# A change to a kernel

A Trainium2 kernel in Tile for eight cores. Each change is traced through the code before it is run; then its result is given, and at the end why.

## The inputs

From the reference program:

~~~python
kernel_name = 'mk_hybrid_d1_jaxref_r8_28cec6'
~~~

The reference program's inputs, by name, type and shape, before any split over the cores:

~~~text
L0_attn_a_x: bfloat16 [4, 512, 256]
L0_attn_a_w_y: bfloat16 [256, 256]
L0_attn_a_b_y: bfloat16 [256]
L0_attn_a_w_x: bfloat16 [256, 256]
L0_attn_a_b_x: bfloat16 [256]
L0_attn_a_conv_w: bfloat16 [4, 256]
L0_attn_a_conv_b: bfloat16 [256]
L0_attn_a_a_param: bfloat16 [256]
L0_attn_a_w_ig: bfloat16 [256, 256]
L0_attn_a_b_ig: bfloat16 [256]
L0_attn_a_w_ag: bfloat16 [256, 256]
L0_attn_a_b_ag: bfloat16 [256]
L0_attn_a_w_out: bfloat16 [256, 256]
L0_attn_a_b_out: bfloat16 [256]
L0_attn_b_wq: bfloat16 [256, 256]
L0_attn_b_wk: bfloat16 [256, 256]
L0_attn_b_wv: bfloat16 [256, 256]
L0_attn_b_tau: bfloat16 [1]
L0_attn_b_nu: bfloat16 [1]
L0_ffn_gate_w: bfloat16 [16, 256]
L0_ffn_w1: bfloat16 [16, 256, 176]
L0_ffn_w2: bfloat16 [16, 176, 256]
L0_ffn_sw1: bfloat16 [1, 256, 176]
L0_ffn_sw2: bfloat16 [1, 176, 256]
~~~

## The kernel

This version passes the check below. Parts that the changes do not touch are left out, as marked.

~~~python
from concourse import mybir, bass
from concourse.libnrt import (
    PhysicalAddress,
    get_dma_mask_from_physical,
    logical_to_physical_core_id,
    TRN2_NUM_CORES_PER_NODE as NODE,
)
from concourse.masks import make_identity
ACT = mybir.ActivationFunctionType
ALU = mybir.AluOpType
AX = mybir.AxisListType
F32 = mybir.dt.float32
BF = mybir.dt.bfloat16
ALL = [list(range(8))]
EPS = 1e-5
def input_shard_spec():
    return {
        "L0_attn_a_x": (("core_a", "core_b"), "hbm", None),
        "L0_attn_b_wq": ("hbm", None),
        "L0_attn_b_wk": ("hbm", None),
        "L0_attn_b_wv": ("hbm", None),
    }
_PHYS = {}
def _phys(node_id):
    if node_id not in _PHYS:
        _PHYS[node_id] = [logical_to_physical_core_id(l, node_id, trn_type="TRN2") for l in range(NODE)]
    return _PHYS[node_id]
def arms(tc):
    for arm in tc.SwitchCoreId([mybir.EngineType.Pool], n=2 * NODE):
        phys = _phys(arm.node_id_4 & 1)
        l = phys.index(arm.pa.phys)
        first = l - l % 8
        yield l % 8, arm.pa.phys, phys[first:first + 8]
def mask_of(src, dst, n, taken=0):
    free = get_dma_mask_from_physical(src, dst) & ~taken
    es = [e for e in range(16) if free >> e & 1][:n]
    assert len(es) == n
    return sum(1 << e for e in es)
def transfer(out, in_, dst, mask, sem):
    pa = PhysicalAddress.from_phys(dst)
    return bass.RemoteDMATransfer(
        dma_engine_mask=mask,
        srcs=[in_],
        dsts=[bass.Dst(out, rid=pa.rid, pnc=pa.pnc, write_sem=sem)],
    )
def kernel(tc, ins, outs):
    nc = tc.nc
    A = lambda n: ins["L0_attn_a_" + n]
    B = lambda n: ins["L0_attn_b_" + n]
    Fn = lambda n: ins["L0_ffn_" + n]
    out = outs[0]
    V, S, G, T = nc.vector, nc.scalar, nc.gpsimd, nc.tensor
    import contextlib
    with contextlib.ExitStack() as es:
        cst = es.enter_context(tc.sbuf_pool(name="cst", bufs=1))
        wk_ = es.enter_context(tc.sbuf_pool(name="wrk", bufs=2))
        ET = mybir.EngineType
# ... lines 58 to 60 left out
        def one(k, name, dt=F32):
            return ps1.tile([128, 512 if dt == F32 else 1024], dt, tag="b%d" % k, name=name)
        def tl(shape, dt, name):
            return cst.tile(shape, dt, name=name)
        def big(name="big"):
            return ps.tile([128, 1024], F32, tag="big", name=name)
        def sm(name="sm"):
            return ps.tile([128, 512], F32, tag="sm", name=name)
        def smb(name="smb"):
            return ps.tile([128, 1024], BF, tag="sm", name=name)
        def accs(name="acc"):
            return [psa.tile([128, 512], F32, tag="acc%d" % b, name=name + str(b)) for b in range(2)]
        V_ = lambda ap: ap.rearrange("p (q c) -> p c q", c=2)
# ... lines 74 to 79 left out
        def ldvec(i, n):
            nc.sync.dma_start(out=vecs[:, i, :], in_=A(n)[:].rearrange("(p c) -> p c", c=2))
# ... lines 82 to 99 left out
        tn = tl([128, 2], BF, "tn")
# ... lines 101 to 104 left out
        wo = tl([128, 2, 256], BF, "wo")
# ... lines 106 to 115 left out
        for q in range(2):
            nc.sync.dma_start(out=w1[:, 8 * q:8 * q + 8], in_=w1d[8 * q:8 * q + 8].rearrange("e (p c) h -> p e c h", c=2))
        nc.sync.dma_start(out=w1[:, 16], in_=Fn("sw1")[0].rearrange("(p c) h -> p c h", c=2))
        w2 = tl([128, 24, 256], BF, "w2")
        w2d = Fn("w2")
        nc.sync.dma_start(out=w2[:, 22, :], in_=Fn("sw2")[0, 0:128, :])
        nc.sync.dma_start(out=w2[0:48, 23, :], in_=Fn("sw2")[0, 128:176, :])
        for g in range(4):
            for q in range(4):
                nc.sync.dma_start(out=w2[32 * q:32 * q + 32, 5 * g:5 * g + 5, :], in_=w2d[4 * g + q, 0:160, :].rearrange("(c r) d -> r c d", r=32))
        for q in range(8):
            nc.sync.dma_start(out=w2[16 * q:16 * q + 16, 20:22, :], in_=w2d[:, 160:176, :].rearrange("(i q) p d -> q p i d", q=8)[q])
        fin = [tl([128, 8, 256], BF, "fin%d" % b) for b in range(2)]
        for b in range(2):
            nc.sync.dma_start(out=fin[b][:], in_=A("x")[0].rearrange("(p b) d -> p b d", p=128)[:, b].unsqueeze(1).to_broadcast([128, 8, 256]))
        S.preload_act_table_set("natural_log_exp_and_others")
        wrm = tl([128, 512], BF, "wrm")
        V.memset(wrm[:], 0.0)
        hsrc = tl([128, 2], F32, "hsrc")
        V.memset(hsrc[:, 0:1], 1.0)
        V.memset(hsrc[:, 1:2], 0.0)
        epst = tl([128, 1], F32, "epst")
        V.memset(epst[:], EPS)
        one23 = tl([128, 1], F32, "one23")
        V.memset(one23[:], 1.0 + 2.0 ** -23)
        lnh = tl([128, 1], F32, "lnh")
        V.memset(lnh[:], float(-0.6931471805599453))
        tiny = tl([128, 1], F32, "tiny")
        V.memset(tiny[:], 2.0 ** -63)
        e8 = tl([128, 1], F32, "e8")
        V.memset(e8[:], 1e-8)
        z256 = tl([128, 256], F32, "z256")
        V.memset(z256[:], 0.0)
        hsnd = tl([128, 2, 2], F32, "hsnd")
        V.memset(hsnd[:, 1], 0.0)
        hal = tl([128, 2, 2, 3], BF, "hal")
        V.memset(hal[:, 1], 0.0)
        gs8 = tl([128, 2, 8], F32, "gs8")
        V.memset(gs8[:, :, 4:8], -9.0)
        ident = tl([128, 128], BF, "ident")
        make_identity(nc, ident[:])
        def warm(n, rhs=None, early=True):
            wps = one(1, "wps") if early else sm("wps")
            for _ in range(n):
                r = wrm[:] if rhs is None else rhs
                T.matmul(out=wps[:, 0:r.shape[1]], lhsT=wrm[:, 0:128], rhs=r, start=True, stop=True)
        warm(9)
        hm = tl([128, 1], F32, "hm")
        with tc.collective(replica_groups=ALL, shared_outs=[hm[:]], sems=1, alternate_barrier_sems=True) as cc:
            for r, me, chip in arms(tc):
                cc.remote_dma_fused([transfer(hm[:], hsrc[:, r % 2:r % 2 + 1], chip[r ^ 1], mask_of(me, chip[r ^ 1], 4), cc.sems[0].sem)])
            mrow = tl([5, 256], BF, "mrow")
            G.memset(mrow[:], 1.0)
            G.affine_select(out=mrow[:, 0:3], in_=mrow[:, 0:3], pattern=[[1, 3]], compare_op=ALU.is_ge, fill=0.0, base=-3, channel_multiplier=1)
            ones = tl([1, 128], BF, "ones")
            G.memset(ones[:], 1.0)
            cc.wait_inc(cc.sems[0], 4, acquire=[hm[:]])
        row = lambda x, b: x[b] if isinstance(x, list) else x[:, b, :]
        def stats2(xin, st, mv):
            for b in range(2):
                V.bn_stats(out=st[:, b, :], in_=row(xin, b))
            for b in range(2):
                V.bn_aggr(out=mv[:, b, :], in_=st[:, b, :])
        def stats(xin, b, st, mv):
            V.bn_stats(out=st[:, b, :], in_=xin[:, b, :])
            V.bn_aggr(out=mv[:, b, :], in_=st[:, b, :])
        def rstd(mv, rs, sl):
            S.activation(out=rs[:, sl], in_=mv[:, sl, 1], func=ACT.Ln, bias=epst[:])
            S.activation(out=rs[:, sl], in_=rs[:, sl], func=ACT.Exp, scale=-0.5)
        def center(xin, xn, mv, rs, b):
            V.tensor_scalar(out=xn[:, b, :], in0=row(xin, b), scalar1=mv[:, b, 0:1], scalar2=rs[:, b:b + 1], op0=ALU.subtract, op1=ALU.mult)
        def lnt():
            return (wk_.tile([128, 2, 6], F32, name="st"), wk_.tile([128, 2, 2], F32, name="mv"),
                    wk_.tile([128, 2], F32, name="rs"), wk_.tile([128, 2, 256], BF, name="xn"))
        def transpose_b(xn, pt, b):
            for c in range(2):
                T.transpose(out=pt[:, c * 256 + b * 128:c * 256 + (b + 1) * 128], in_=V_(xn[:, b, :])[:, c], identity=ident[:])
# ... lines 193 to 198 left out
        S.activation(out=spa[:], in_=ap_, func=ACT.Abs)
        S.activation(out=spa[:], in_=spa[:], func=ACT.Exp, scale=-1.0)
        S.activation(out=spa[:], in_=spa[:], func=ACT.Ln, bias=1.0)
        S.preload_act_table_set("gelu_and_others")
        wk = [tl([128, 2, 256], BF, "wk%d" % k) for k in range(4)]
        def wkk(k):
            V.tensor_tensor(out=wk[k][:], in0=wx[:], in1=cwb[:, k:k + 1, :].to_broadcast([128, 2, 256]), op=ALU.mult)
# ... lines 206 to 208 left out
        pt = one(0, "pt", BF)
        transpose_b(xn, pt, 1)
        transpose_b(xn, pt, 0)
        wkk(3)
        V.tensor_copy(out=hal[:, 0], in_=ptv(pt)[:, :, 1, 125:128])
        hin = tl([128, 2, 3], BF, "hin")
        with tc.collective(replica_groups=ALL, shared_outs=[hin[:]], sems=1, alternate_barrier_sems=True) as cc:
            for r, me, chip in arms(tc):
                cc.remote_dma_fused([transfer(hin[:], hal[:, r % 2], chip[r ^ 1], mask_of(me, chip[r ^ 1], 4), cc.sems[0].sem)])
            G.tensor_tensor(out=brow[0:4, :], in0=cw4[:], in1=bxb[:], op=ALU.mult)
            G.tensor_scalar(out=mrow[:, 0:3], in0=mrow[:, 0:3], scalar1=hm[0:5, 0:1], scalar2=None, op0=ALU.max)
            cc.wait_inc(cc.sems[0], 4, acquire=[hin[:]])
        tri = tl([128, 128], BF, "tri")
        G.memset(tri[:], 1.0)
        G.affine_select(out=tri[:], in_=tri[:], pattern=[[1, 128]], compare_op=ALU.is_ge, fill=0.0, base=0, channel_multiplier=-1)
        qkv = tl([128, 4, 24, 32], BF, "qkv")
        G.memset(qkv[:, :, :, 16:32], 0.0)
        G.memset(qkv[:, :, 8:16, 16:18], 1.0)
        G.memset(qkv[:, :, 16:24, 16], 1.0)
        SGN = lambda: G.tensor_scalar(out=qkv[:, :, 0:8, 16], in0=qkv[:, :, 8:16, 16], scalar1=sgn[:, 0:1], scalar2=None, op0=ALU.mult)
        cbx = tl([128, 2, 4, 32], BF, "cbx")
        G.memset(cbx[:], 0.0)
        w1p = tl([128, 2, 22, 128], BF, "w1p")
        def pack(copy, g, cs=(0, 1)):
            for c in cs:
                copy(out=w1p[:, c, 5 * g:5 * g + 5, :].rearrange("p k (q r) -> p k q r", r=32), in_=w1[:, 4 * g:4 * g + 4, c, 0:160].rearrange("p q (k r) -> p k q r", r=32))
        pack(G.tensor_copy, 0)
        pack(G.tensor_copy, 1)
        pack(G.tensor_copy, 2, (0,))
        py = [one(4 + m, "py%d" % m) for m in range(2)]
        pc = [one(2 + m, "pc%d" % m) for m in range(2)]
        def tap(m, k):
            for c in range(2):
                T.matmul(out=pc[m][:, 0:256], lhsT=V_(wk[k][:, c, :])[:, m], rhs=xT[c][:, k:k + 256], start=(k == 3 and c == 0), stop=False)
# ... lines 243 to 249 left out
        V.tensor_copy(out=byf[:], in_=vecs[:, 3, :])
# ... lines 251 to 262 left out
        hb = tl([128, 2, 2], F32, "hb")
        V.tensor_scalar(out=hb[:], in0=vecs[:, 1:3, :], scalar1=0.5, scalar2=None, op0=ALU.mult)
        V.tensor_scalar(out=spm[:], in0=ap_, scalar1=0.0, scalar2=None, op0=ALU.max)
        V.tensor_tensor(out=c2[:], in0=spa[:], in1=spm[:], op=ALU.add)
        V.tensor_scalar(out=c2[:], in0=c2[:], scalar1=-4.0, scalar2=None, op0=ALU.mult)
        cv = tl([128, 2, 256], BF, "cv")
        for m in range(2):
            for k in (2, 1, 0):
                tap(m, k)
            T.matmul(out=pc[m][:, 0:256], lhsT=V_(brow[:])[:, m], rhs=mrow[:], start=False, stop=True)
            if m == 0:
                tnf = tl([128, 2], F32, "tnf")
                ntau = tl([128, 1], F32, "ntau")
                V.tensor_copy(out=tnf[:], in_=tn[:])
                V.tensor_scalar(out=ntau[:], in0=tnf[:, 0:1], scalar1=-1.0, scalar2=None, op0=ALU.mult)
                V.tensor_tensor(out=ntau[:], in0=ntau[:], in1=tnf[:, 0:1], op=ALU.min)
                sgn = tl([128, 1], F32, "sgn")
                V.tensor_scalar(out=sgn[:], in0=tnf[:, 0:1], scalar1=0.0, scalar2=None, op0=ALU.is_ge)
                V.tensor_scalar(out=sgn[:], in0=sgn[:], scalar1=-2.0, scalar2=1.0, op0=ALU.mult, op1=ALU.add)
                wide = tl([1, 1], mybir.dt.int32, "wide")
                V.tensor_scalar(out=wide[:], in0=ntau[0:1, :], scalar1=-32.0, scalar2=None, op0=ALU.is_lt)
            V.tensor_copy(out=cv[:, m], in_=pc[m][:, 0:256])
        _, wv = nc.values_load_multi_w_load_instructions(wide[0:1, 0:1], min_val=0, max_val=1, skip_runtime_bounds_check_because="the DVE wrote a comparison")
        wv = wv[0]
        th = tl([128, 2, 256], F32, "th")
        tx = tl([128, 2, 256], F32, "tx")
        pa = [[one(0, "pa00"), one(4, "pa01")], [one(5, "pa10"), one(6, "pa11")]]
        def gate(g, m):
            w = (wag, wig)[g]
            for c in range(2):
                T.matmul(out=pa[g][m][:, 0:256], lhsT=V_(w[:, c, :])[:, m], rhs=cv[:, c, :], start=c == 0, stop=c == 1)
        SGN()
        warm(3, wk[0][:, 0, :])
        a = tl([128, 2, 256], F32, "a")
        a2 = tl([128, 2, 256], F32, "a2")
        mu = tl([128, 2, 256], F32, "mu")
        nx = tl([128, 2, 256], F32, "nx")
        hh = tl([128, 2, 256], F32, "hh")
        ca = tl([128, 2, 256], F32, "ca")
        hy = tl([128, 2, 256], BF, "hy")
        cy = tl([128, 2, 256], BF, "cy")
        for m in range(2):
            gate(0, m)
            S.activation(out=th[:, m, :], in_=pa[0][m][:, 0:256], func=ACT.Tanh, bias=hb[:, 0, m:m + 1], scale=0.5)
        for m in range(2):
            S.activation(out=a[:, m, :], in_=th[:, m, :], func=ACT.Exp, bias=c2[:, m:m + 1], scale=c2[:, m:m + 1])
            V.scalar_tensor_tensor(out=a2[:, m, 0:1], in0=a[:, m, 0:1], scalar=hm[:, 0:1], in1=a[:, m, 0:1], op0=ALU.mult, op1=ALU.mult)
            V.tensor_tensor(out=a2[:, m, 1:256], in0=a[:, m, 1:256], in1=a[:, m, 1:256], op=ALU.mult)
        for m in range(2):
            gate(1, m)
            S.activation(out=tx[:, m, :], in_=pa[1][m][:, 0:256], func=ACT.Tanh, bias=hb[:, 1, m:m + 1], scale=0.5)
            V.scalar_tensor_tensor(out=nx[:, m], in0=tx[:, m], scalar=1.0, in1=cv[:, m], op0=ALU.add, op1=ALU.mult)
        S.preload_act_table_set("natural_log_exp_and_others")
        for m in range(2):
            V.tensor_tensor_scan(out=ca[:, m, :], data0=a[:, m, :], data1=z256[:], initial=1.0, op0=ALU.mult, op1=ALU.add)
        V.tensor_tensor(out=cy[:], in0=ca[:], in1=yg[:], op=ALU.mult)
        for m in range(2):
            S.activation(out=mu[:, m], in_=a2[:, m], func=ACT.Ln, bias=one23[:], scale=-1.0)
            S.activation(out=mu[:, m], in_=mu[:, m], func=ACT.Exp, scale=0.5, bias=lnh[:])
            V.tensor_tensor(out=nx[:, m], in0=nx[:, m], in1=mu[:, m], op=ALU.mult)
            V.tensor_tensor_scan(out=hh[:, m, :], data0=a[:, m, :], data1=nx[:, m, :], initial=0.0, op0=ALU.mult, op1=ALU.add)
        V.tensor_copy(out=hsnd[:, 0], in_=hh[:, :, 255])
        h0 = tl([128, 2], F32, "h0")
        with tc.collective(replica_groups=ALL, shared_outs=[h0[:]], sems=1, alternate_barrier_sems=True) as cc:
            for r, me, chip in arms(tc):
                cc.remote_dma_fused([transfer(h0[:], hsnd[:, r % 2], chip[r ^ 1], mask_of(me, chip[r ^ 1], 4), cc.sems[0].sem)])
            cc.wait_inc(cc.sems[0], 4, acquire=[h0[:]])
        V.tensor_tensor(out=hy[:, 0], in0=hh[:, 0], in1=yg[:, 0], op=ALU.mult)
        V.tensor_tensor(out=hy[:, 1], in0=hh[:, 1], in1=yg[:, 1], op=ALU.mult)
        wo2 = tl([128, 2, 256], BF, "wo2")
        for c in range(2):
            V.tensor_scalar(out=wo2[:, c, :], in0=wo[:, c, :], scalar1=h0[:, c:c + 1], scalar2=None, op0=ALU.mult)
        gwT = tl([128, 2, 16], BF, "gwT")
        wT = tl([128, 2, 384], BF, "wT")
        pg = one(2, "pg", BF)
        for c in range(2):
            T.transpose(out=pg[:, c * 16:(c + 1) * 16], in_=V_(gw[:])[:, c], identity=ident[0:16, 0:16])
        pw = one(7, "pw", BF)
        for i in range(3):
            for c in range(2):
                T.transpose(out=pw[:, c * 384 + i * 128:c * 384 + (i + 1) * 128], in_=V_(wqkv[:, i, :])[:, c], identity=ident[:])
        warm(23)
        S.copy(out=gwT[:], in_=pg[:, 0:32].rearrange("p (c e) -> p c e", c=2))
        S.copy(out=wT[:], in_=pw[:, 0:768].rearrange("p (c e) -> p c e", c=2))
        for c in range(2):
            S.copy(out=w1p[:, c, 20:22, :].rearrange("p k (q r) -> p (k q) r", r=16), in_=w1[:, 0:16, c, 160:176])
        pack(S.copy, 2, (1,))
        pack(S.copy, 3)
        x1 = tl([128, 2, 256], F32, "x1")
        es1.close()
        psa = es.enter_context(tc.psum_pool(name="psa", bufs=1))
        es2 = es.enter_context(contextlib.ExitStack())
        ps = es2.enter_context(tc.psum_pool(name="ps", bufs=2))
        po = accs("po")
        for b in range(2):
            o = po[b][:, 0:256]
            T.matmul(out=o, lhsT=ones[:], rhs=bo[:], start=True, stop=False)
            T.matmul(out=o, lhsT=ident[:], rhs=x0[:, b, :], start=False, stop=False)
            for c in range(2):
                T.matmul(out=o, lhsT=hy[:, c, b * 128:(b + 1) * 128], rhs=wo[:, c, :], start=False, stop=False)
        for b in range(2):
            for c in range(2):
                T.matmul(out=po[b][:, 0:256], lhsT=cy[:, c, b * 128:(b + 1) * 128], rhs=wo2[:, c, :], start=False, stop=c == 1)
        warm(14, cy[:, 0, :], False)
        ln = lnt()
        pov = [po[b][:, 0:256] for b in range(2)]
        stats2(pov, ln[0], ln[1])
        MASKS = [[i] * 32 for i in range(4)] + [[4 + 2 * i] * 16 + [5 + 2 * i] * 16 for i in range(2)]
        ORD = [23, 22] + list(range(22))
        def w1chunk(ch, c):
            if ch < 22:
                return w1p[:, c, ch, :]
            return w1[:, 16, c, 0:128] if ch == 22 else w1[:, 16, c, 128:176]
        cbt = tl([128, 6, 256], BF, "cbt")
        hid = tl([128, 24, 256], BF, "hid")
        def moe(xin, ln, emit, idle=lambda: None, post=lambda b: None, lull=(0, 0)):
            st, mv, rs, xn = ln
            rstd(mv, rs, slice(0, 2))
            S.preload_act_table_set("silu_and_others")
            center(xin, xn, mv, rs, 0)
            center(xin, xn, mv, rs, 1)
            xt = wk_.tile([128, 2, 256], BF, name="xt")
            for b in range(2):
                pt = smb("pt")
                transpose_b(xn, pt, b)
                if b == 0:
                    warm(lull[0], xn[:, 0, :], False)
                V.tensor_copy(out=xt[:, :, b * 128:(b + 1) * 128], in_=ptv(pt)[:, :, b])
            warm(lull[1], xn[:, 0, :], False)
            pg = sm("pgate")
# ... lines 393 to 395 left out
            s = wk_.tile([128, 2, 16], F32, name="s")
            S.activation(out=s[:], in_=pg[:, 0:32].rearrange("p (b e) -> p b e", b=2), func=ACT.Tanh, scale=0.5)
            idle()
            def up(q):
                pw = big("pw1")
                for j in range(4):
                    ch = ORD[q * 4 + j]
                    n = 48 if ch == 23 else 128
                    for c in range(2):
                        T.matmul(out=pw[0:n, j * 256:(j + 1) * 256], lhsT=w1chunk(ch, c), rhs=xt[:, c, :], start=c == 0, stop=c == 1)
                if q > 0:
                    S.activation(out=hid[:, q * 4:q * 4 + 4, :], in_=pw[:].rearrange("p (j t) -> p j t", j=4), func=ACT.Silu)
                else:
                    S.activation(out=hid[0:48, 0, :], in_=pw[0:48, 0:256], func=ACT.Silu)
                    S.activation(out=hid[:, 1:4, :], in_=pw[:, 256:1024].rearrange("p (j t) -> p j t", j=3), func=ACT.Silu)
            sv = s[:].rearrange("p b (g i j) -> p (b g) i j", i=2, j=2)
            mx = wk_.tile([128, 8, 2], F32, name="mx")
            sp = wk_.tile([128, 8, 2], F32, name="sp")
            t1 = wk_.tile([128, 8], F32, name="t1")
            t2 = wk_.tile([128, 8], F32, name="t2")
            tp = wk_.tile([128, 2, 16], F32, name="tp")
            g8 = wk_.tile([128, 2, 8], F32, name="g8")
            m8 = wk_.tile([128, 2, 8], F32, name="m8")
            dn = wk_.tile([128, 2], F32, name="dn")
            cbm = wk_.tile([128, 2, 16], F32, name="cbm")
# ... lines 421 to 436 left out
            V.reciprocal(out=dn[:], in_=dn[:])
            dnb = lambda n: dn[:].unsqueeze(2).unsqueeze(3).to_broadcast([128, 2, 4, n])
            V.tensor_tensor(out=cbx[:, :, :, 0:4], in0=cbm[:].rearrange("p b (i q) -> p b q i", q=4), in1=dnb(4), op=ALU.mult)
            for i in range(2):
# ... lines 441 to 444 left out
            for b in range(2):
                T.transpose(out=pct[:, b * 128:(b + 1) * 128], in_=cbx[:, b].rearrange("p q s -> p (q s)"), identity=ident[:])
            ct = wk_.tile([128, 256], BF, name="ct")
            V.tensor_copy(out=ct[:], in_=pct[:, 0:256])
            ac = accs("ac")
            def down(ks, b):
                for k in ks:
                    ch = ORD[k]
                    n = 48 if ch == 23 else 128
                    T.matmul(out=ac[b][:, 0:256], lhsT=hid[0:n, k, b * 128:(b + 1) * 128], rhs=w2[0:n, ch, :], start=k == 0, stop=k == 23)
            def weigh(lo, hi, n):
                for k in range(lo, hi):
                    V.stream_shuffle(out=cbt[:, k, :].bitcast(F32), in_=ct[:].bitcast(F32), mask=MASKS[k])
                w = cbt[:, lo:hi, :] if n == hi - lo else cbt[:, lo:hi, :].to_broadcast([128, n, 256])
                h = hid[:, 2 + 5 * lo:2 + 5 * lo + n, :]
                V.tensor_tensor(out=h, in0=h, in1=w, op=ALU.mult)
            up(4)
            down([0, 1], 0)
            down([0, 1], 1)
            up(5)
            S.preload_act_table_set("natural_log_exp_and_others")
# ... lines 466 to 468 left out
            for g in range(2):
                for b in range(2):
                    down(range(2 + 5 * g, 7 + 5 * g), b)
            down(range(12, 24), 0)
            emit(0, ac[0][:, 0:256])
            down(range(12, 24), 1)
            post(0)
            emit(1, ac[1][:, 0:256])
            post(1)
        x2 = tl([128, 2, 256], F32, "x2")
        l2 = lnt()
        def emit1(b, p):
            V.tensor_tensor(out=x2[:, b, :], in0=p, in1=x1[:, b, :], op=ALU.add)
            stats(x2, b, l2[0], l2[1])
            rstd(l2[1], l2[2], slice(b, b + 1))
            center(x2, l2[3], l2[1], l2[2], b)
        def keep():
            for b in range(2):
                S.copy(out=x1[:, b, :], in_=pov[b])
        xa = []
        def post1(b):
            pt = smb("pt3")
            transpose_b(l2[3], pt, b)
            xt3 = tl([128, 2, 128], BF, "xt3%d" % b)
            S.copy(out=xt3[:], in_=ptv(pt)[:, :, b])
            x_ = tl([128, 2, 2, 128], BF, "xa%d" % b)
            xa.append(x_)
            with tc.collective(replica_groups=ALL, shared_outs=[x_[:]], sems=1, alternate_barrier_sems=True) as cc:
                for r, me, chip in arms(tc):
                    m1 = mask_of(me, chip[r ^ 1], 8)
                    m2 = mask_of(me, me, 8, m1)
                    cc.remote_dma_fused([transfer(x_[:, r % 2], xt3[:], chip[r ^ 1], m1, cc.sems[0].sem),
                                         transfer(x_[:, r % 2], xt3[:], me, m2, cc.sems[0].sem)])
                cc.wait_inc(cc.sems[0], 16, acquire=[x_[:]])
        moe(pov, ln, emit1, keep, post1)
        qkT = tl([128, 4, 512], BF, "qkT")
        pqs, sss = [], []
        pvr = accs("pvr")[0]
        for b in range(2):
            pq = big("pq")
            for hf in range(2):
                for c in range(2):
                    T.matmul(out=pq[:, hf * 512:hf * 512 + 256], lhsT=xa[b][:, hf, c, :], rhs=wT[:, c, 0:256], start=c == 0, stop=c == 1)
            pqs.append(pq[:].rearrange("p (t x) -> p t x", t=2)[:, :, 0:256])
            sss.append(wk_.tile([128, 2, 16], F32, name="ss"))
        for b in range(2):
            for hf in range(2):
                for c in range(2):
                    T.matmul(out=pvr[:, (2 * hf + b) * 128:(2 * hf + b) * 128 + 128], lhsT=xa[b][:, hf, c, :], rhs=wT[:, c, 256:384], start=c == 0, stop=c == 1)
        def invnorm(ss, mid=None, *m):
            S.activation(out=ss, in_=ss, func=ACT.Ln, bias=tiny[:])
            S.activation(out=ss, in_=ss, func=ACT.Exp, scale=0.5)
            if mid is not None:
                mid(*m)
            S.activation(out=ss, in_=ss, func=ACT.Ln, bias=e8[:])
            S.activation(out=ss, in_=ss, func=ACT.Exp, scale=-1.0)
        def square(b):
            sq = wk_.tile([128, 2, 256], F32, name="sq")
            S.activation(out=sq[:], in_=pqs[b], func=ACT.Square)
            V.tensor_reduce(out=sss[b][:].rearrange("p t h -> p (t h)"), in_=sq[:].rearrange("p t (h d) -> p (t h) d", d=16), axis=AX.X, op=ALU.add)
        def scale_qk(b):
            V.tensor_tensor(out=qkv[:, b:4:2, 0:16, 0:16], in0=pqs[b].rearrange("p t (h d) -> p t h d", d=16), in1=sss[b][:].unsqueeze(3).to_broadcast([128, 2, 16, 16]), op=ALU.mult)
        def flip(b):
            qT_ = qkT[:].rearrange("p g (t b x) -> p t g b x", t=2, b=2)
            for i, z in enumerate("qk"):
                pt = smb("pt" + z) if b == 0 else ps.tile([128, 2048], BF, tag="big", name="pt" + z)
                for t in range(2):
                    for g in range(2):
                        T.transpose(out=pt[:, (2 * t + g) * 128:(2 * t + g + 1) * 128], in_=qkv[:, 2 * t + b, (2 * i + g) * 4:(2 * i + g + 1) * 4, :].rearrange("p h d -> p (h d)"), identity=ident[:])
                o, n = qT_[:, :, 2 * i:2 * i + 2, b], pt[:, 0:512].rearrange("p (t g x) -> p t g x", t=2, g=2)
                if i == 0:
                    V.tensor_scalar(out=o, in0=n, scalar1=tnf[:, 0:1], scalar2=None, op0=ALU.mult)
                else:
                    S.copy(out=o, in_=n)
        vsq = tl([128, 32, 16], F32, "vsq")
        vss = tl([128, 32], F32, "vss")
        vr = pvr[:, 0:512].rearrange("p (h d) -> p h d", d=16)
        def scale_v():
            V.tensor_scalar(out=vss[:], in0=vss[:], scalar1=1e-8, scalar2=None, op0=ALU.add)
            V.reciprocal(out=vss[:], in_=vss[:])
            V.tensor_scalar(out=vss[:], in0=vss[:], scalar1=tnf[:, 1:2], scalar2=None, op0=ALU.mult)
            V.tensor_tensor(out=qkv[:, :, 16:24, 0:16], in0=pvr[:, 0:512].rearrange("p (t h d) -> p t h d", t=4, d=16), in1=vss[:].rearrange("p (t h) -> p t h", t=4).unsqueeze(3).to_broadcast([128, 4, 8, 16]), op=ALU.mult)
        square(0)
        invnorm(sss[0][:], square, 1)
        scale_qk(0)
        invnorm(sss[1][:])
        S.activation(out=vsq[:], in_=vr, func=ACT.Square)
        scale_qk(1)
        for b in range(2):
            flip(b)
        V.tensor_reduce(out=vss[:], in_=vsq[:], axis=AX.X, op=ALU.add)
        ms = tl([128, 512], F32, "ms")
        mx = tl([128, 4, 8], F32, "mx")
        with tc.If(wv > 0):
            for tb in range(4):
                n = (tb + 1) * 128
# ... lines 565 to 580 left out
        OFF = [0, 512, 1024, 896]
        pT = tl([128, 8, 1280], BF, "pT")
        att = tl([128, 2, 4, 64], BF, "att")
        rec = tl([128, 4, 8], F32, "rec")
        atr = [tl([128, 2, 2, 64], BF, "atr%d" % g) for g in range(2)]
        x3 = tl([128, 2, 256], F32, "x3")
        def scores(hd, kb, o):
            g, j = hd // 4, hd % 4
            T.matmul(out=o, lhsT=qkT[32 * j:32 * j + 32, 2 + g, kb * 128:(kb + 1) * 128], rhs=qkT[32 * j:32 * j + 32, g, kb * 128:512], start=True, stop=True)
        def probs(s):
            sl = 4 * (s % 2) + 2 * (s // 2)
            A, B_ = sl, sl + 1
# ... lines 593 to 620 left out
        def pvmm(s):
            for t in range(2):
                sl, hd = 4 * (s % 2) + 2 * (s // 2) + t, 4 * (s // 2) + 2 * (s % 2) + t
                for qb in range(4):
                    for kb in range(qb + 1):
                        o = OFF[kb] + (qb - kb) * 128
                        T.matmul(out=pv[qb // 2][:, (qb % 2) * 256 + hd * 32:(qb % 2) * 256 + hd * 32 + 17], lhsT=pT[:, sl, o:o + 128], rhs=qkv[:, kb, 16 + hd, 0:17], start=kb == 0, stop=kb == qb)
        l3 = lnt()
        def send(g):
            pvv = [pv[i][:].rearrange("p (q h d) -> p q h d", q=2, d=32)[:, :, 4 * g:4 * g + 4] for i in range(2)]
            rr = [rec[:, 2 * i:2 * i + 2, 4 * g:4 * g + 4] for i in range(2)]
            for i in range(2):
                V.reciprocal(out=rr[i], in_=pvv[i][:, :, :, 16])
            for i in range(2):
                V.tensor_tensor(out=att[:, g, 2 * i:2 * i + 2].rearrange("p q (h d) -> p q h d", d=16), in0=pvv[i][:, :, :, 0:16], in1=rr[i].unsqueeze(3).to_broadcast([128, 2, 4, 16]), op=ALU.mult)
            with tc.collective(replica_groups=ALL, shared_outs=[atr[g][:]], sems=1, alternate_barrier_sems=True) as cc:
                for r, me, chip in arms(tc):
                    p = r % 2
                    m1 = mask_of(me, chip[r ^ 1], 8)
                    m2 = mask_of(me, me, 8, m1)
                    cc.remote_dma_fused([transfer(atr[g][:, p], att[:, g, 2 * (1 - p):2 * (1 - p) + 2], chip[r ^ 1], m1, cc.sems[0].sem),
                                         transfer(atr[g][:, p], att[:, g, 2 * p:2 * p + 2], me, m2, cc.sems[0].sem)])
                cc.wait_inc(cc.sems[0], 16, acquire=[atr[g][:]])
        st3 = tl([128, 2, 2, 6], F32, "st3")
        def add3(g, b):
            V.tensor_tensor(out=x3[:, b, :].rearrange("p (s c) -> p s c", s=2)[:, :, 64 * g:64 * g + 64], in0=x2[:, b, :].rearrange("p (s c) -> p s c", s=2)[:, :, 64 * g:64 * g + 64],
                            in1=atr[g][:, :, b, :], op=ALU.add)
        def stat3(g, b):
            V.bn_stats(out=st3[:, b, g, :], in_=x3[:, b, :].rearrange("p (s c) -> p s c", s=2)[:, :, 64 * g:64 * g + 64])
# ... lines 650 to 652 left out
        bk = lambda: ps3.tile([128, 512], F32, tag="sb", name="sb")[:]
# ... lines 654 to 664 left out
        stat3(0, 0)
        stat3(0, 1)
        pvmm(3)
        send(1)
        es3.close()
        ps = es.enter_context(tc.psum_pool(name="ps4", bufs=2))
        warm(15, att[:, 1].rearrange("p q c -> p (q c)"), False)
        for b in range(2):
            add3(1, b)
        for b in range(2):
            stat3(1, b)
        for b in range(2):
            V.bn_aggr(out=l3[1][:, b, :], in_=st3[:, b])
        yo = [tl([128, 256], BF, "yo%d" % b) for b in range(2)]
        def emit2(b, p):
            V.tensor_tensor(out=yo[b][:], in0=p, in1=x3[:, b, :], op=ALU.add)
        moe(x3, l3, emit2, lull=(0, 3))
        ov = out[:, :, :].rearrange("b t d -> (b t) d").rearrange("(r k p) d -> p r k d", p=128, k=2)
        with tc.collective(replica_groups=ALL, shared_outs=[fin[0][:], fin[1][:]], sems=2, alternate_barrier_sems=True) as cc:
            for b in range(2):
                for r, me, chip in arms(tc):
                    cc.remote_dma_fused([transfer(fin[b][:, r], yo[b][:], chip[0], mask_of(me, chip[0], 16 if r < 4 else 8), cc.sems[b].sem)])
                for r, me, chip in arms(tc):
                    if r == 0:
                        cc.wait_inc(cc.sems[b], 96, acquire=[fin[b][:]])
                with tc.If(pid == 0):
                    nc.sync.dma_start(out=ov[:, :, b], in_=fin[b][:])
~~~

## The check

Each version is built for the chip and then run in the instruction-level simulator with its race detector on. The run must end, and the outputs must be finite and agree with the reference within bounds. A version can fail by a data race, a semaphore race, a deadlock, NaN or inf, wrong values, a read of memory that it has not written, or a refusal by the build. The simulator fills memory that was never written with NaN and refuses most reads of bytes that still belong to an earlier tile. Tile gives a tile its slot at its first write; tiles of one tag take their slots in the order in which the code first writes them, while other ready work may be reordered; a deadlock over slots is found when the kernel is built. The race detector takes semaphore waits and drains, with what follows from them, as order. Queue order serves between TensorE's matmuls and transposes, except in the row-tile case below; on another engine it does not order a compute instruction's write after an earlier compute instruction's read, whatever the distance. It also counts as data races, when nothing orders them, two engines on one PSUM bank and 32-partition quadrant, reads included; two matmuls from different row tiles of one tiling mode into one bank and quadrant; and two Pool instructions in which different Q7 cores both read or both write the same 16 partitions, the cores being counted from each operand's start partition. A wait on an engine's compute instruction covers its earlier compute instructions. Most reads of SBUF or PSUM bytes last written under another tensor's name are refused, padding included.

## Change 1, to the kernel above

~~~diff
--- before.py
+++ after.py
@@ -125,9 +125,10 @@
                 nc.sync.dma_start(out=w2[32 * q:32 * q + 32, 5 * g:5 * g + 5, :], in_=w2d[4 * g + q, 0:160, :].rearrange("(c r) d -> r c d", r=32))
         for q in range(8):
             nc.sync.dma_start(out=w2[16 * q:16 * q + 16, 20:22, :], in_=w2d[:, 160:176, :].rearrange("(i q) p d -> q p i d", q=8)[q])
-        fin = [tl([128, 8, 256], BF, "fin%d" % b) for b in range(2)]
-        for b in range(2):
-            nc.sync.dma_start(out=fin[b][:], in_=A("x")[0].rearrange("(p b) d -> p b d", p=128)[:, b].unsqueeze(1).to_broadcast([128, 8, 256]))
+        fin = [tl([128, 8, 256], BF, "fin0")] + [tl([128, 8, 128], BF, "fin%d" % i) for i in (1, 2)]
+        for i in range(3):
+            n = 128 if i else 256
+            nc.sync.dma_start(out=fin[i][:], in_=A("x")[0].rearrange("(p b) d -> p b d", p=128)[:, 0, 0:n].unsqueeze(1).to_broadcast([128, 8, n]))
         S.preload_act_table_set("natural_log_exp_and_others")
         wrm = tl([128, 512], BF, "wrm")
         V.memset(wrm[:], 0.0)
@@ -142,8 +143,6 @@
         V.memset(lnh[:], float(-0.6931471805599453))
         tiny = tl([128, 1], F32, "tiny")
         V.memset(tiny[:], 2.0 ** -63)
-        e8 = tl([128, 1], F32, "e8")
-        V.memset(e8[:], 1e-8)
         z256 = tl([128, 256], F32, "z256")
         V.memset(z256[:], 0.0)
         hsnd = tl([128, 2, 2], F32, "hsnd")
@@ -152,6 +151,10 @@
         V.memset(hal[:, 1], 0.0)
         gs8 = tl([128, 2, 8], F32, "gs8")
         V.memset(gs8[:, :, 4:8], -9.0)
+        lne8 = tl([128, 1], F32, "lne8")
+        V.memset(lne8[:], -18.420680743952367)
+        cen = tl([128, 2, 128], BF, "cen")
+        V.memset(cen[:, 1], -1.0 / 256)
         ident = tl([128, 128], BF, "ident")
         make_identity(nc, ident[:])
         def warm(n, rhs=None, early=True):
@@ -270,29 +273,28 @@
             for k in (2, 1, 0):
                 tap(m, k)
             T.matmul(out=pc[m][:, 0:256], lhsT=V_(brow[:])[:, m], rhs=mrow[:], start=False, stop=True)
-            if m == 0:
-                tnf = tl([128, 2], F32, "tnf")
-                ntau = tl([128, 1], F32, "ntau")
-                V.tensor_copy(out=tnf[:], in_=tn[:])
-                V.tensor_scalar(out=ntau[:], in0=tnf[:, 0:1], scalar1=-1.0, scalar2=None, op0=ALU.mult)
-                V.tensor_tensor(out=ntau[:], in0=ntau[:], in1=tnf[:, 0:1], op=ALU.min)
-                sgn = tl([128, 1], F32, "sgn")
-                V.tensor_scalar(out=sgn[:], in0=tnf[:, 0:1], scalar1=0.0, scalar2=None, op0=ALU.is_ge)
-                V.tensor_scalar(out=sgn[:], in0=sgn[:], scalar1=-2.0, scalar2=1.0, op0=ALU.mult, op1=ALU.add)
-                wide = tl([1, 1], mybir.dt.int32, "wide")
-                V.tensor_scalar(out=wide[:], in0=ntau[0:1, :], scalar1=-32.0, scalar2=None, op0=ALU.is_lt)
             V.tensor_copy(out=cv[:, m], in_=pc[m][:, 0:256])
-        _, wv = nc.values_load_multi_w_load_instructions(wide[0:1, 0:1], min_val=0, max_val=1, skip_runtime_bounds_check_because="the DVE wrote a comparison")
-        wv = wv[0]
+        tnf = tl([128, 2], F32, "tnf")
+        ntau = tl([128, 1], F32, "ntau")
+        V.tensor_copy(out=tnf[:], in_=tn[:])
+        V.tensor_scalar(out=ntau[:], in0=tnf[:, 0:1], scalar1=-1.0, scalar2=None, op0=ALU.mult)
+        V.tensor_tensor(out=ntau[:], in0=ntau[:], in1=tnf[:, 0:1], op=ALU.min)
+        sgn = tl([128, 1], F32, "sgn")
+        V.tensor_scalar(out=sgn[:], in0=tnf[:, 0:1], scalar1=0.0, scalar2=None, op0=ALU.is_ge)
+        V.tensor_scalar(out=sgn[:], in0=sgn[:], scalar1=-2.0, scalar2=1.0, op0=ALU.mult, op1=ALU.add)
+        wide = tl([1, 1], mybir.dt.int32, "wide")
+        V.tensor_scalar(out=wide[:], in0=ntau[0:1, :], scalar1=-32.0, scalar2=None, op0=ALU.is_lt)
         th = tl([128, 2, 256], F32, "th")
         tx = tl([128, 2, 256], F32, "tx")
         pa = [[one(0, "pa00"), one(4, "pa01")], [one(5, "pa10"), one(6, "pa11")]]
-        def gate(g, m):
+        def gate(g, m, cs):
             w = (wag, wig)[g]
-            for c in range(2):
+            for c in cs:
                 T.matmul(out=pa[g][m][:, 0:256], lhsT=V_(w[:, c, :])[:, m], rhs=cv[:, c, :], start=c == 0, stop=c == 1)
         SGN()
-        warm(3, wk[0][:, 0, :])
+        for g in range(2):
+            for m in range(2):
+                gate(g, m, (0,))
         a = tl([128, 2, 256], F32, "a")
         a2 = tl([128, 2, 256], F32, "a2")
         mu = tl([128, 2, 256], F32, "mu")
@@ -302,16 +304,18 @@
         hy = tl([128, 2, 256], BF, "hy")
         cy = tl([128, 2, 256], BF, "cy")
         for m in range(2):
-            gate(0, m)
+            gate(0, m, (1,))
             S.activation(out=th[:, m, :], in_=pa[0][m][:, 0:256], func=ACT.Tanh, bias=hb[:, 0, m:m + 1], scale=0.5)
         for m in range(2):
             S.activation(out=a[:, m, :], in_=th[:, m, :], func=ACT.Exp, bias=c2[:, m:m + 1], scale=c2[:, m:m + 1])
             V.scalar_tensor_tensor(out=a2[:, m, 0:1], in0=a[:, m, 0:1], scalar=hm[:, 0:1], in1=a[:, m, 0:1], op0=ALU.mult, op1=ALU.mult)
             V.tensor_tensor(out=a2[:, m, 1:256], in0=a[:, m, 1:256], in1=a[:, m, 1:256], op=ALU.mult)
         for m in range(2):
-            gate(1, m)
+            gate(1, m, (1,))
             S.activation(out=tx[:, m, :], in_=pa[1][m][:, 0:256], func=ACT.Tanh, bias=hb[:, 1, m:m + 1], scale=0.5)
             V.scalar_tensor_tensor(out=nx[:, m], in0=tx[:, m], scalar=1.0, in1=cv[:, m], op0=ALU.add, op1=ALU.mult)
+        _, wv = nc.values_load_multi_w_load_instructions(wide[0:1, 0:1], min_val=0, max_val=1, skip_runtime_bounds_check_because="the DVE wrote a comparison")
+        wv = wv[0]
         S.preload_act_table_set("natural_log_exp_and_others")
         for m in range(2):
             V.tensor_tensor_scan(out=ca[:, m, :], data0=a[:, m, :], data1=z256[:], initial=1.0, op0=ALU.mult, op1=ALU.add)
@@ -329,6 +333,7 @@
             cc.wait_inc(cc.sems[0], 4, acquire=[h0[:]])
         V.tensor_tensor(out=hy[:, 0], in0=hh[:, 0], in1=yg[:, 0], op=ALU.mult)
         V.tensor_tensor(out=hy[:, 1], in0=hh[:, 1], in1=yg[:, 1], op=ALU.mult)
+        pack(G.tensor_copy, 3)
         wo2 = tl([128, 2, 256], BF, "wo2")
         for c in range(2):
             V.tensor_scalar(out=wo2[:, c, :], in0=wo[:, c, :], scalar1=h0[:, c:c + 1], scalar2=None, op0=ALU.mult)
@@ -341,14 +346,21 @@
         for i in range(3):
             for c in range(2):
                 T.transpose(out=pw[:, c * 384 + i * 128:c * 384 + (i + 1) * 128], in_=V_(wqkv[:, i, :])[:, c], identity=ident[:])
-        warm(23)
+        warm(19)
         S.copy(out=gwT[:], in_=pg[:, 0:32].rearrange("p (c e) -> p c e", c=2))
-        S.copy(out=wT[:], in_=pw[:, 0:768].rearrange("p (c e) -> p c e", c=2))
+        wTa = tl([128, 2, 384], BF, "wTa")
+        S.copy(out=wTa[:], in_=pw[:, 0:768].rearrange("p (c e) -> p c e", c=2))
+        pcen = [one(3, "pcen0"), one(5, "pcen1")]
+        for c in range(2):
+            for k in range(2):
+                T.matmul(out=pcen[c][:, 0:384], lhsT=cen[:, (c + k) % 2], rhs=wTa[:, k, :], start=k == 0, stop=k == 1)
         for c in range(2):
             S.copy(out=w1p[:, c, 20:22, :].rearrange("p k (q r) -> p (k q) r", r=16), in_=w1[:, 0:16, c, 160:176])
         pack(S.copy, 2, (1,))
-        pack(S.copy, 3)
+        for c in range(2):
+            S.copy(out=wT[:, c, :], in_=pcen[c][:, 0:384])
         x1 = tl([128, 2, 256], F32, "x1")
+        G.tensor_scalar(out=cen[:, 0], in0=ident[:], scalar1=-1.0 / 256, scalar2=None, op0=ALU.add)
         es1.close()
         psa = es.enter_context(tc.psum_pool(name="psa", bufs=1))
         es2 = es.enter_context(contextlib.ExitStack())
@@ -358,8 +370,9 @@
             o = po[b][:, 0:256]
             T.matmul(out=o, lhsT=ones[:], rhs=bo[:], start=True, stop=False)
             T.matmul(out=o, lhsT=ident[:], rhs=x0[:, b, :], start=False, stop=False)
-            for c in range(2):
-                T.matmul(out=o, lhsT=hy[:, c, b * 128:(b + 1) * 128], rhs=wo[:, c, :], start=False, stop=False)
+        for c in range(2):
+            for b in range(2):
+                T.matmul(out=po[b][:, 0:256], lhsT=hy[:, c, b * 128:(b + 1) * 128], rhs=wo[:, c, :], start=False, stop=False)
         for b in range(2):
             for c in range(2):
                 T.matmul(out=po[b][:, 0:256], lhsT=cy[:, c, b * 128:(b + 1) * 128], rhs=wo2[:, c, :], start=False, stop=c == 1)
@@ -375,7 +388,7 @@
             return w1[:, 16, c, 0:128] if ch == 22 else w1[:, 16, c, 128:176]
         cbt = tl([128, 6, 256], BF, "cbt")
         hid = tl([128, 24, 256], BF, "hid")
-        def moe(xin, ln, emit, idle=lambda: None, post=lambda b: None, lull=(0, 0)):
+        def moe(xin, ln, emit, idle=lambda: None, post=lambda b: None, lull=(0, 0), split=False):
             st, mv, rs, xn = ln
             rstd(mv, rs, slice(0, 2))
             S.preload_act_table_set("silu_and_others")
@@ -447,11 +460,16 @@
             ct = wk_.tile([128, 256], BF, name="ct")
             V.tensor_copy(out=ct[:], in_=pct[:, 0:256])
             ac = accs("ac")
-            def down(ks, b):
+            parts = [[(ac[0], 0, 256)], [(ac[1], 0, 256)]]
+            if split:
+                parts[1] = [(ac[1], 0, 128), (sm("ac2"), 128, 256)]
+            def down(ks, b, which=None):
                 for k in ks:
                     ch = ORD[k]
                     n = 48 if ch == 23 else 128
-                    T.matmul(out=ac[b][:, 0:256], lhsT=hid[0:n, k, b * 128:(b + 1) * 128], rhs=w2[0:n, ch, :], start=k == 0, stop=k == 23)
+                    for i, (t, lo, hi) in enumerate(parts[b]):
+                        if which in (None, i):
+                            T.matmul(out=t[:, 0:hi - lo], lhsT=hid[0:n, k, b * 128:(b + 1) * 128], rhs=w2[0:n, ch, lo:hi], start=k == 0, stop=k == 23)
             def weigh(lo, hi, n):
                 for k in range(lo, hi):
                     V.stream_shuffle(out=cbt[:, k, :].bitcast(F32), in_=ct[:].bitcast(F32), mask=MASKS[k])
@@ -471,24 +489,34 @@
                     down(range(2 + 5 * g, 7 + 5 * g), b)
             down(range(12, 24), 0)
             emit(0, ac[0][:, 0:256])
-            down(range(12, 24), 1)
-            post(0)
-            emit(1, ac[1][:, 0:256])
-            post(1)
+            if split:
+                for i, (t, lo, hi) in enumerate(parts[1]):
+                    down(range(12, 24), 1, i)
+                    emit(1 + i, t[:, 0:hi - lo])
+            else:
+                down(range(12, 18), 1)
+                post(0)
+                down(range(18, 24), 1)
+                emit(1, ac[1][:, 0:256])
+                post(1)
         x2 = tl([128, 2, 256], F32, "x2")
+        x2b = tl([128, 2, 256], BF, "x2b")
         l2 = lnt()
+        psum2 = []
+        def full2(b):
+            V.tensor_tensor(out=x2[:, b, :], in0=psum2[b], in1=x1[:, b, :], op=ALU.add)
+            stats(x2, b, l2[0], l2[1])
         def emit1(b, p):
-            V.tensor_tensor(out=x2[:, b, :], in0=p, in1=x1[:, b, :], op=ALU.add)
-            stats(x2, b, l2[0], l2[1])
-            rstd(l2[1], l2[2], slice(b, b + 1))
-            center(x2, l2[3], l2[1], l2[2], b)
+            psum2.append(p)
+            V.tensor_tensor(out=x2b[:, b, :], in0=p, in1=x1[:, b, :], op=ALU.add)
+            full2(b)
         def keep():
             for b in range(2):
                 S.copy(out=x1[:, b, :], in_=pov[b])
         xa = []
         def post1(b):
             pt = smb("pt3")
-            transpose_b(l2[3], pt, b)
+            transpose_b(x2b, pt, b)
             xt3 = tl([128, 2, 128], BF, "xt3%d" % b)
             S.copy(out=xt3[:], in_=ptv(pt)[:, :, b])
             x_ = tl([128, 2, 2, 128], BF, "xa%d" % b)
@@ -501,6 +529,17 @@
                                          transfer(x_[:, r % 2], xt3[:], me, m2, cc.sems[0].sem)])
                 cc.wait_inc(cc.sems[0], 16, acquire=[x_[:]])
         moe(pov, ln, emit1, keep, post1)
+        sd = tl([128, 2], F32, "sd")
+        S.activation(out=sd[:], in_=l2[1][:, :, 1], func=ACT.Ln, bias=epst[:])
+        S.activation(out=sd[:], in_=sd[:], func=ACT.Exp, scale=0.5, bias=lne8[:])
+        e8s = tl([128, 2, 2], F32, "e8s")
+        with tc.collective(replica_groups=ALL, shared_outs=[e8s[:]], sems=1, alternate_barrier_sems=True) as cc:
+            for r, me, chip in arms(tc):
+                m1 = mask_of(me, chip[r ^ 1], 4)
+                m2 = mask_of(me, me, 4, m1)
+                cc.remote_dma_fused([transfer(e8s[:, r % 2], sd[:], chip[r ^ 1], m1, cc.sems[0].sem),
+                                     transfer(e8s[:, r % 2], sd[:], me, m2, cc.sems[0].sem)])
+            cc.wait_inc(cc.sems[0], 8, acquire=[e8s[:]])
         qkT = tl([128, 4, 512], BF, "qkT")
         pqs, sss = [], []
         pvr = accs("pvr")[0]
@@ -515,13 +554,15 @@
             for hf in range(2):
                 for c in range(2):
                     T.matmul(out=pvr[:, (2 * hf + b) * 128:(2 * hf + b) * 128 + 128], lhsT=xa[b][:, hf, c, :], rhs=wT[:, c, 256:384], start=c == 0, stop=c == 1)
-        def invnorm(ss, mid=None, *m):
-            S.activation(out=ss, in_=ss, func=ACT.Ln, bias=tiny[:])
-            S.activation(out=ss, in_=ss, func=ACT.Exp, scale=0.5)
+        def invnorm(b, mid=None, *m):
+            ss = sss[b]
+            S.activation(out=ss[:], in_=ss[:], func=ACT.Ln, bias=tiny[:])
+            S.activation(out=ss[:], in_=ss[:], func=ACT.Exp, scale=0.5)
             if mid is not None:
                 mid(*m)
-            S.activation(out=ss, in_=ss, func=ACT.Ln, bias=e8[:])
-            S.activation(out=ss, in_=ss, func=ACT.Exp, scale=-1.0)
+            for t in range(2):
+                S.activation(out=ss[:, t], in_=ss[:, t], func=ACT.Ln, bias=e8s[:, t, b:b + 1])
+            S.activation(out=ss[:], in_=ss[:], func=ACT.Exp, scale=-1.0)
         def square(b):
             sq = wk_.tile([128, 2, 256], F32, name="sq")
             S.activation(out=sq[:], in_=pqs[b], func=ACT.Square)
@@ -544,14 +585,14 @@
         vss = tl([128, 32], F32, "vss")
         vr = pvr[:, 0:512].rearrange("p (h d) -> p h d", d=16)
         def scale_v():
-            V.tensor_scalar(out=vss[:], in0=vss[:], scalar1=1e-8, scalar2=None, op0=ALU.add)
+            V.tensor_tensor(out=vss[:].rearrange("p (t h) -> p t h", t=4), in0=vss[:].rearrange("p (t h) -> p t h", t=4), in1=e8s[:].rearrange("p t b -> p (t b)").unsqueeze(2).to_broadcast([128, 4, 8]), op=ALU.add)
             V.reciprocal(out=vss[:], in_=vss[:])
             V.tensor_scalar(out=vss[:], in0=vss[:], scalar1=tnf[:, 1:2], scalar2=None, op0=ALU.mult)
             V.tensor_tensor(out=qkv[:, :, 16:24, 0:16], in0=pvr[:, 0:512].rearrange("p (t h d) -> p t h d", t=4, d=16), in1=vss[:].rearrange("p (t h) -> p t h", t=4).unsqueeze(3).to_broadcast([128, 4, 8, 16]), op=ALU.mult)
         square(0)
-        invnorm(sss[0][:], square, 1)
+        invnorm(0, square, 1)
         scale_qk(0)
-        invnorm(sss[1][:])
+        invnorm(1)
         S.activation(out=vsq[:], in_=vr, func=ACT.Square)
         scale_qk(1)
         for b in range(2):
@@ -665,27 +706,32 @@
         stat3(0, 0)
         stat3(0, 1)
         pvmm(3)
+        for wps in [bk()]:
+            for _ in range(2):
+                T.matmul(out=wps, lhsT=wrm[:, 0:128], rhs=wrm[:], start=True, stop=True)
         send(1)
         es3.close()
         ps = es.enter_context(tc.psum_pool(name="ps4", bufs=2))
-        warm(15, att[:, 1].rearrange("p q c -> p (q c)"), False)
+        warm(16, att[:, 1].rearrange("p q c -> p (q c)"), False)
         for b in range(2):
             add3(1, b)
         for b in range(2):
             stat3(1, b)
         for b in range(2):
             V.bn_aggr(out=l3[1][:, b, :], in_=st3[:, b])
-        yo = [tl([128, 256], BF, "yo%d" % b) for b in range(2)]
-        def emit2(b, p):
-            V.tensor_tensor(out=yo[b][:], in0=p, in1=x3[:, b, :], op=ALU.add)
-        moe(x3, l3, emit2, lull=(0, 3))
+        COL = [(0, 0, 256), (1, 0, 128), (1, 128, 256)]
+        yo = [tl([128, hi - lo], BF, "yo%d" % i) for i, (b, lo, hi) in enumerate(COL)]
+        def emit2(i, p):
+            b, lo, hi = COL[i]
+            V.tensor_tensor(out=yo[i][:], in0=p, in1=x3[:, b, lo:hi], op=ALU.add)
+        moe(x3, l3, emit2, lull=(0, 3), split=True)
         ov = out[:, :, :].rearrange("b t d -> (b t) d").rearrange("(r k p) d -> p r k d", p=128, k=2)
-        with tc.collective(replica_groups=ALL, shared_outs=[fin[0][:], fin[1][:]], sems=2, alternate_barrier_sems=True) as cc:
-            for b in range(2):
+        with tc.collective(replica_groups=ALL, shared_outs=[f[:] for f in fin], sems=3, alternate_barrier_sems=True) as cc:
+            for i, (b, lo, hi) in enumerate(COL):
                 for r, me, chip in arms(tc):
-                    cc.remote_dma_fused([transfer(fin[b][:, r], yo[b][:], chip[0], mask_of(me, chip[0], 16 if r < 4 else 8), cc.sems[b].sem)])
+                    cc.remote_dma_fused([transfer(fin[i][:, r], yo[i][:], chip[0], mask_of(me, chip[0], 16 if r < 4 else 8), cc.sems[i].sem)])
                 for r, me, chip in arms(tc):
                     if r == 0:
-                        cc.wait_inc(cc.sems[b], 96, acquire=[fin[b][:]])
+                        cc.wait_inc(cc.sems[i], 96, acquire=[fin[i][:]])
                 with tc.If(pid == 0):
-                    nc.sync.dma_start(out=ov[:, :, b], in_=fin[b][:])
+                    nc.sync.dma_start(out=ov[:, :, b, lo:hi], in_=fin[i][:])
~~~

### Trace

**Step 1. Hunks in order.**
- `fin` becomes three tiles (256, 128 and 128 columns) with three loads.
- `e8` goes; `lne8` and `cen` [128, 2, 128] BF are added, with a memset of `cen[:, 1]`.
- The `tnf`/`sgn`/`wide` block moves out of the m loop, and the load of `wide` moves later. `gate` takes `cs`, and the c=0 matmuls are hoisted, replacing `warm(3)`.
- `pack(G.tensor_copy, 3)` replaces the scalar one; `warm(23)` becomes 19.
- `wTa`, `pcen` (tags b3, b5) and four matmuls with `cen` are added. `wT` is copied from `pcen`. A Pool `tensor_scalar` into `cen[:, 0]` is added.
- The `po` loop is reordered.
- `moe` gains `split`; `ac2` takes tag sm; the `down` calls are cut differently.
- `x2b` replaces the centred `l2[3]` in the transposes. `sd`, `e8s` and a collective are added; `invnorm` and `scale_v` use `e8s`.
- Two matmuls go to `bk()`; `yo` has three tiles; the last collective has three semaphores.

**Step 2. `fin`.** Bytes per partition before: 2 × 8·256·2 = 8192. After: 4096 + 2048 + 2048 = 8192. The loads fill all columns of each tile, with n = 256, 128, 128. The contents only initialise the tiles, since `fin[i][:, r]` for r = 0..7 is overwritten by the transfers, so reading index 0 of the rearranged rows for all three is harmless.

**Step 3. Who writes `cen` before its reads?** The first writer is `V.memset(cen[:, 1], -1.0 / 256)`, which covers only index 1, bytes 256..511 of each partition. Index 0 has one writer in the diff: `G.tensor_scalar(out=cen[:, 0], in0=ident[:], scalar1=-1.0 / 256, scalar2=None, op0=ALU.add)`. `cen` is a new name, so the omitted lines, which the change does not touch, cannot write it. The readers are `T.matmul(out=pcen[c][:, 0:384], lhsT=cen[:, (c + k) % 2], ...)`:
- c=0, k=0: index 0
- c=0, k=1: index 1
- c=1, k=0: index 1
- c=1, k=1: index 0

In the code, the matmul loop stands before the copies into `w1p`, `pack(S.copy, 2, (1,))`, the `wT` copies, `x1`, and only then the `G.tensor_scalar`.

**Step 4. Could the Pool write be scheduled ahead of the matmuls?** Tile builds its dependencies from the order in which accesses are traced. The matmul reads `cen[:, 0]` first and the Pool instruction writes it later, which is a write-after-read edge: the write waits for the matmul. Reordering of ready work cannot reverse that edge. So on every schedule the c=0, k=0 matmul loads as its stationary operand 128 columns that nothing has written. The `cst` pool has one slot per name and is never closed before this point, so no earlier tile supplies those bytes under this name. The result would flow through `pcen[0]` and `pcen[1]` into `wT`, then into `pq`, `pvr` and the output. The read itself is the first thing wrong.

**Step 5. Is something earlier broken? Moved block and gates.** `sgn` is written before `SGN()` is called, and `tnf` before its uses in `flip` and `scale_v`. `wide` is written before the moved `values_load`, and `wv` is first used in `tc.If(wv > 0)`, later still. The hoisted gate matmuls read `cv[:, 0]`, written by the m=0 copy. Their targets are b0, b4, b5 and b6, four separate banks. The Trainium skill's PSUM page says a `first_mm` clears bits over the whole bank for the written quadrants, so groups open at once disturb each other only within one bank and quadrant. Each gate group here has its own bank, and c=1 follows with start false. The earlier `py` tiles on b4 and b5 are evacuated in lines left out; the allocator must release them before pa01 and pa10 in either version. No fault is visible here.

**Step 6. `pcen` banks.** b3 last held `pc[1]`, read by the `cv` copy; b5 last held `pa[1][0]`, read by the `tx` Tanh. Both are consumed well before. Width 384 fp32 fits 512. `wTa` is written whole by the scalar copy before the matmuls read it.

**Step 7. `pack(G.tensor_copy, 3)`.** It copies SBUF to SBUF into chunks 15..19 of `w1p`; both operands are legal for Pool, and chunks 20..21 are left to the scalar copy. That closes it.

**Step 8. `split`.** `parts[1]` holds `(ac[1], 0, 128)` and `(sm("ac2"), 128, 256)`. In `down(ks, 1)` with which=None both are written, k=0 starting each and k=23 ending each via `which` 0 and 1. The sm tag has two slots; the earlier sm tiles `pt` and `pgate` are read before `ac2` needs its slot. `emit(1 + i)` gives i = 1, 2, matching `COL`. Nothing printed blocks.

**Step 9. `e8s` and the last collective.** Each core gets 4 engines from its peer and 4 from itself, 8 in all, and the wait is 8. `m2` excludes `m1`. `sd` is written whole before the transfers; `e8s[:, 0]` and `[:, 1]` are both filled. In the last collective each i has its own semaphore: 4 × 16 + 4 × 8 = 96, as waited. `ov[:, :, b, lo:hi]` matches `fin[i]`.

**Step 10. `x2b`.** Written by `emit1` for each b before `post1(b)` transposes it. `full2` reads the same PSUM slice on the same engine. That closes.

**Step 11. Weighing.** The certain fault is the read of `cen[:, 0]` before its only writer, forced by the write-after-read edge on every schedule. The NaN fill could also show it as NaN downstream, but the cause, and the first thing met, is a read of never-written memory. No earlier fault was found in the printed lines; part of `moe` and `probs` is left out. The forecast is a failure by an uninitialised read at the first `pcen` matmul.

Verdict before the run: it reads memory that it has not written, or goes out of bounds (chance of passing: 3 in 100).

### Result

The version read memory that it had not written, or went out of bounds.

~~~text
concourse.bass_interp.WorkerFailure: Worker process crashed during simulation: 1 (exit code 1), 2 (exit code 1), 3 (exit code 1), 4 (exit code 1), 5 (exit code 1), 6 (exit code 1), 8 (exit code 1)
Worker 1 raised RuntimeError: Attempt to read data for sbuf tensor cen_206 (id: 37) accessed memory that's uninitialized
(The other workers' errors are in this exception's `raised`, and on stderr.)
~~~

## Trying a fix

Steps 3 and 4 found this: the uninitialized `cen_206` is index 0 of `cen`, which the `pcen` matmuls load before its only writer. A repair has to issue that Pool write before them; directly after `make_identity` its one input, `ident`, is complete.

~~~diff
--- before.py
+++ after.py
@@ -158,4 +158,5 @@
         ident = tl([128, 128], BF, "ident")
         make_identity(nc, ident[:])
+        G.tensor_scalar(out=cen[:, 0], in0=ident[:], scalar1=-1.0 / 256, scalar2=None, op0=ALU.add)
         def warm(n, rhs=None, early=True):
             wps = one(1, "wps") if early else sm("wps")
@@ -361,5 +362,4 @@
             S.copy(out=wT[:, c, :], in_=pcen[c][:, 0:384])
         x1 = tl([128, 2, 256], F32, "x1")
-        G.tensor_scalar(out=cen[:, 0], in0=ident[:], scalar1=-1.0 / 256, scalar2=None, op0=ALU.add)
         es1.close()
         psa = es.enter_context(tc.psum_pool(name="psa", bufs=1))
~~~

Both halves of `cen` are now written before the matmuls, which become ordinary dependent reads. The diagonal value 255/256 and -1/256 are exact in bf16, so the product centres `wTa` as intended. No tile or PSUM bank is added, and both Pool operands start at partition 0. What remains is a fault that the early stop hid, perhaps in the `e8s` collective, the split `down` or the three-part output; the printed lines show none. Chance of passing: 84 in 100.

The patched version passed the check.

The pass confirms that the early Pool write supplies index 0 of `cen` and that the rest of change 1 holds in this check; the patched version was not run on a chip. The patch cures the fault and gives up nothing of the change. By the same rule, a place in the straight-line code after `make_identity` and ahead of the `pcen` loop would serve too, for example (not run) behind `G.memset(cbx[:], 0.0)`. The write also need not be the Pool's, as the text before the run has it: the repair needs some write of index 0 before the matmuls. No run tested the change's other hunks one by one.

## Why change 1 failed

The deciding rule comes from the stated check: a matmul's read of its operands needs an earlier write of those bytes. That Tile keeps the traced order of a read and a later write of the same bytes comes from the way it tracks dependencies. Before the change there was no centring matrix: `wT` was copied straight from `pw`, which the transposes had filled.

A chip would be harmed too (not run): PE would take whatever SBUF held as weights, and `wT`, then `pq` and `pvr`, could be wrong with no error.

The trace in hindsight. The forecast was right, and by the true cause. Steps 3 and 4 decided it, and they hold. Recounted: `fin` takes 8192 bytes before and after; 4 × 16 + 4 × 8 = 96; 4 + 4 = 8 for `e8s`; all agree. Step 5 left the evacuation of `py` to lines left out, and step 8 relied on a partly unseen `moe`. Since the patched version keeps both unchanged, its pass settles those doubts for the simulator. The runs showed no second fault.

To carry over. When a change adds a tile that is filled in parts, check for each part that its write is traced before the first instruction that reads it, running modular indices such as `(c + k) % 2` by hand.
